# A change to a kernel

A Trainium2 kernel in Tile. Each change is traced through the code before it is run; then its result is given, and at the end why.

## The inputs

From the reference program:

~~~python
kernel_name = 'mk_rec_standalone_d1_rec_eca47e'
def setup_inputs(seed: int = 0):
    np.random.seed(seed)
    _w = jnp.asarray
    def _rec_inputs():
        import jax
        import jax.numpy as jnp
        _rk = jax.random.key(seed)
        r_x = -0.000520686 + 1.00062 * jax.random.normal(jax.random.fold_in(_rk, 1), (4096, 32, 16), jnp.float32)
        return r_x
    r_x = _rec_inputs()
    def _L0_rec_setup():
        import jax, jax.numpy as jnp
        import numpy as np
        EPS = 1e-05
        ROWS, FIELDS, EMB = (4096, 32, 16)
        def _batchnorm(h, gamma, beta):
            mean = jnp.mean(h, axis=(0, 2), keepdims=True)
            var = jnp.var(h, axis=(0, 2), keepdims=True)
            return (h - mean) * jax.lax.rsqrt(var + EPS) * gamma[None, :, None] + beta[None, :, None]
        def _cin_layer(out, x, W, b, gamma, beta):
            r, _, e = x.shape
            h = jnp.einsum('rne,rfe->rnfe', out, x).reshape(r, -1, e)
            h = jnp.einsum('rce,oc->roe', h, W) + b[None, :, None]
            return _batchnorm(h, gamma, beta)
        key = jax.random.key(seed)
        k = jax.random.split(key, 5)
        x = jax.random.normal(k[0], (ROWS, FIELDS, EMB), dtype=jnp.float32)
        W1 = jax.random.normal(k[1], (128, 1024), dtype=jnp.float32) * (1.0 / np.sqrt(1024))
        b1 = jax.random.normal(k[2], (128,), dtype=jnp.float32) * 0.01
        W2 = jax.random.normal(k[3], (128, 2048), dtype=jnp.float32) * (1.0 / np.sqrt(2048))
        b2 = jax.random.normal(k[4], (128,), dtype=jnp.float32) * 0.01
        g1 = jnp.ones((128,), jnp.float32)
        beta1 = jnp.zeros((128,), jnp.float32)
        g2 = jnp.ones((128,), jnp.float32)
        beta2 = jnp.zeros((128,), jnp.float32)
        return {'x': x, 'W1': W1, 'b1': b1, 'g1': g1, 'beta1': beta1, 'W2': W2, 'b2': b2, 'g2': g2, 'beta2': beta2}
    _L0_rec_all = _L0_rec_setup()
    _L0_rec_in = {k: v for k, v in _L0_rec_all.items() if k in ('W1', 'b1', 'g1', 'beta1', 'W2', 'b2', 'g2', 'beta2', )}
    del _L0_rec_all
    return {
        "r_x": r_x,
        "L0_rec_W1": _L0_rec_in["W1"],
        "L0_rec_b1": _L0_rec_in["b1"],
        "L0_rec_g1": _L0_rec_in["g1"],
        "L0_rec_beta1": _L0_rec_in["beta1"],
        "L0_rec_W2": _L0_rec_in["W2"],
        "L0_rec_b2": _L0_rec_in["b2"],
        "L0_rec_g2": _L0_rec_in["g2"],
        "L0_rec_beta2": _L0_rec_in["beta2"],
    }
~~~

## The kernel

This version passes the check below.

~~~python
from contextlib import ExitStack
import concourse.bass as bass
import concourse.tile as tile
from concourse import mybir
from concourse._compat import with_exitstack
FP = mybir.dt.float32
BF = mybir.dt.bfloat16
AF = mybir.ActivationFunctionType
ALU = mybir.AluOpType
AX = mybir.AxisListType
P = 128
ROWS, FIELDS, EMB = 4096, 32, 16
SITES = ROWS * EMB
T = 1024
NT = SITES // T
BLK = 512
KEEP = 64
EPS = 1e-5
OFF_A, OFF_B, OFF_D = (1, 1), (0, 5), (18, -3)
XROWS = 50
SB = 8
PARTS = [(0, 3), (48, 3), (96, 2)]
FIRST1, LAST1 = [512, 512], [512, 256, 256]
START, MID = 11, (20, 6)
FIRST2, LAST2 = [256, 256, 512], [512, 256, 256]
def fields(off):
    return [
        (off[0] + (2 * gh + gl) * off[1] + i) % FIELDS
        for gh in range(2) for i in range(FIELDS) for gl in range(2)
    ]
def pairs():
    a, b, d = (fields(o) for o in (OFF_A, OFF_B, OFF_D))
    c = b[64:] + b[:64]
    return [list(zip(*xy)) for xy in ((a, b), (a, d), (c, d), (b, d))]
SQUARES = next(m for m, c in enumerate(pairs()) if any(n == f for n, f in c))
def segments(first, last):
    found = []
    for t in range(NT):
        c = 0
        for w in first if t == 0 else last if t == NT - 1 else [T]:
            found.append((t, c, w))
            c += w
    return found
def blocks(w):
    return [slice(k, min(k + BLK, w)) for k in range(0, w, BLK)]
@with_exitstack
def tile_cin(ctx: ExitStack, tc: tile.TileContext, x, w1, w2, wl, bn, sel, out):
    nc = tc.nc
    const = ctx.enter_context(tc.tile_pool(name="const", bufs=1))
    dram = ctx.enter_context(tc.tile_pool(name="dram", bufs=1, space=bass.MemoryType.DRAM))
    psum = ctx.enter_context(tc.tile_pool(name="psum", bufs=4, space=bass.MemoryType.PSUM))
    xpool = ctx.enter_context(tc.tile_pool(name="xpool", bufs=4))
    rpool = ctx.enter_context(tc.tile_pool(name="rpool", bufs=9))
    ppool = ctx.enter_context(tc.tile_pool(name="ppool", bufs=2))
    qpool = ctx.enter_context(tc.tile_pool(name="qpool", bufs=4))
    zpool = ctx.enter_context(tc.tile_pool(name="zpool", bufs=5))
    ctx.enter_context(tc.manual_schedule())
    def ctile(name, shape, dtype=FP):
        return const.tile(shape, dtype, tag=name, name=name)
    def xat(t, row, col, dims):
        return bass.AP(x.tensor, x.offset + (t * XROWS + row) * T + col, dims)
    w1_sb = ctile("w1", [P, 4, P])
    w1m_sb = ctile("w1m", [P, 4, P])
    small = ctile("small", [P, 10 + SB])
    w2_sb = ctile("w2", [P, 16, P])
    sel_sb = ctile("sel", [KEEP, P + 8])
    wl1_sb = ctile("wl1", [P, P], BF)
    zeros = ctile("zeros", [P, BLK], BF)
    wl2_sb = ctile("wl2", [P, SB, P], BF)
    d1 = const.tile([P, ROWS // 2], FP, tag="d", name="d1")
    columns = [small[:, k : k + 1] for k in range(10 + SB)]
    (b1, g1, beta1, b2, g2, beta2, unequal), part, mine = columns[:7], columns[7:10], columns[10:]
    def pair_weights(m):
        if m == SQUARES:
            nc.vector.scalar_tensor_tensor(
                w1_sb[:, m, :], w1m_sb[:, m, :], unequal, w1_sb[:, m, :], ALU.mult, ALU.add
            )
        else:
            nc.vector.tensor_tensor(w1_sb[:, m, :], w1_sb[:, m, :], w1m_sb[:, m, :], ALU.add)
    def split(value, first, second, third, rest):
        nc.scalar.copy(first, value)
        yield
        nc.vector.tensor_tensor(rest, value, first, ALU.subtract)
        nc.scalar.copy(second, rest)
        yield
        nc.vector.tensor_tensor(third, rest, second, ALU.subtract)
    def leftover_weights():
        wl_sb = rpool.tile([P, T], FP, tag="r", name="wl")[:, : 4 * P].rearrange("p (a b c) -> p a b c", a=2, b=2)
        nc.gpsimd.dma_start(wl_sb, wl)
        yield
        w = rpool.tile([P, T], FP, tag="r", name="wlw")[:, : 2 * P].rearrange("p (a c) -> p a c", a=2)
        rest = rpool.tile([P, T], FP, tag="r", name="wlr")[:, : 2 * P].rearrange("p (a c) -> p a c", a=2)
        p = ppool.tile([P, 3, T], BF, tag="p3", name="wlp")[:, :, : 2 * P].rearrange("p k (a c) -> p k a c", a=2)
        nc.vector.tensor_tensor(w, wl_sb[:, :, 0, :], wl_sb[:, :, 1, :], ALU.add)
        yield from split(w, p[:, 0], p[:, 1], p[:, 2], rest)
        nc.vector.tensor_scalar(wl1_sb, p[:, 0, 0], part[0], None, ALU.mult)
        for k in (1, 2):
            nc.vector.scalar_tensor_tensor(wl1_sb, p[:, k, 0], part[k], wl1_sb, ALU.mult, ALU.add)
        for g in range(SB):
            if g == 2:
                yield
            nc.vector.tensor_scalar(wl2_sb[:, g, :], p[:, 2, 1], mine[g], None, ALU.mult)
        yield
    def keep_warm(n):
        ps = psum.tile([P, T], FP, tag="ps", name="warm")
        for _ in range(n):
            nc.tensor.matmul(ps[:, :BLK], zeros[:, :P], zeros, start=True, stop=True)
    count = {}
    def statistics(ps, w, stats):
        for b in blocks(w):
            n = count.get(id(stats), 0)
            nc.vector.bn_stats(stats[:, n, :], ps[:, b])
            count[id(stats)] = n + 1
    def sums(d, row, h):
        w = h.shape[1]
        nc.vector.tensor_reduce(
            d[:, row : row + w // EMB], h.rearrange("p (r e) -> p r e", e=EMB), AX.X, ALU.add
        )
    def batchnorm(stats, bias, gamma, beta, l):
        mv, ve, sd, r, rg, c, mean = (
            ctile(f"{n}{l}", [P, 2 if n == "mv" else 1]) for n in ("mv", "ve", "sd", "r", "rg", "c", "mean")
        )
        ss = ctile(f"ss{l}", [P, 3])
        nc.vector.bn_aggr(mv, stats.rearrange("p a b -> p (a b)"))
        nc.vector.tensor_scalar(ve, mv[:, 1:2], EPS, None, ALU.add)
        nc.scalar.activation(sd, ve, AF.Sqrt)
        nc.vector.tensor_scalar(mean, mv[:, 0:1], bias, -1.0, ALU.add, ALU.mult)
        nc.vector.reciprocal(r, sd)
        nc.vector.tensor_scalar(c, r, r, ve, ALU.mult, ALU.mult)
        nc.vector.tensor_scalar(rg, r, gamma, None, ALU.mult)
        nc.vector.tensor_scalar(c, c, -0.5, 1.5, ALU.mult, ALU.add)
        nc.vector.tensor_tensor(ss[:, 0:1], rg, c, ALU.mult)
        nc.vector.scalar_tensor_tensor(ss[:, 1:2], mean, ss[:, 0:1], beta, ALU.mult, ALU.add)
        return ss
    h = [dram.tile([KEEP, T], FP, tag=f"h{t}", name=f"h{t}") for t in range(NT)]
    segs = segments(FIRST1, LAST1)
    N = len(segs)
    stats1 = const.tile([P, sum(len(blocks(w)) for *_, w in segs), 6], FP, tag="stats", name="stats1")
    xs, zs, pss, ls, ps3, qs, ds = {}, {}, {}, {}, {}, {}, {}
    def load1(s):
        t, c0, w = segs[s]
        xt = xs[s] = xpool.tile([P, 4, T], FP, tag="x", name="xt")
        for k, off in ((2, OFF_B), (0, OFF_A), (3, OFF_D)):
            for gh in range(2):
                nc.sync.dma_start(
                    xt[KEEP * gh : KEEP * (gh + 1), k, :w],
                    xat(t, off[0] + 2 * gh * off[1], c0, [[T, FIELDS], [off[1] * T, 2], [1, w]]),
                )
    def load_leftover(t, c0, w):
        ls[t, c0] = [rpool.tile([P, T], FP, tag="r", name="l") for _ in range(2)]
        for k, l in enumerate(ls[t, c0]):
            nc.sync.dma_start(l[:, :w], xat(t, 16 * k, c0, [[XROWS * T, SB], [T, 16], [1, w]]))
    def leftover(t, c0, w):
        if t not in ps3:
            ps3[t] = ppool.tile([P, 3, T], BF, tag="p3", name="p3")
        p3 = ps3[t][:, :, c0 : c0 + w]
        l, m = (one[:, :w] for one in ls.pop((t, c0)))
        nc.vector.tensor_tensor(l, l, m, ALU.mult)
        yield from split(l, p3[:, 0], p3[:, 1], p3[:, 2], m)
    def spread(s, queue=nc.sync):
        t, c0, w = segs[s]
        q = qs[s] = qpool.tile([P, T], BF, tag="q", name="q")
        g = 16 * (t % SB)
        for k, (row, copies) in enumerate(PARTS):
            src = ps3[t - t % SB][g : g + 16, k, c0 : c0 + w]
            queue.dma_start(
                q[row : row + 16 * copies, :w], src.unsqueeze(1).to_broadcast([16, copies, w])
            )
    def turn(s):
        xt, w = xs[s], segs[s][2]
        nc.scalar.copy(xt[:KEEP, 1, :w], xt[KEEP:, 2, :w])
        nc.scalar.copy(xt[KEEP:, 1, :w], xt[:KEEP, 2, :w])
    def products1(s):
        xt, w = xs.pop(s), segs[s][2]
        zs[s] = []
        for u, (one, two) in enumerate(((0, slice(2, 4)), (3, slice(1, 3)))):
            z = zpool.tile([P, 2, T], FP, tag="z", name="z")
            if s == 0:
                for k in range(2):
                    pair_weights(2 * u + k)
                    nc.vector.tensor_tensor(z[:, k, :w], xt[:, one, :w], xt[:, two, :w][:, k, :], ALU.mult)
            else:
                nc.vector.tensor_tensor(
                    z[:, :, :w], xt[:, one, :w].unsqueeze(1).to_broadcast([P, 2, w]), xt[:, two, :w], ALU.mult
                )
            zs[s] += [z[:, 0, :], z[:, 1, :]]
    def matmul1(s):
        ps = pss[s] = psum.tile([P, T], FP, tag="ps", name="ps")
        for b in blocks(segs[s][2]):
            for m, z in enumerate(zs[s]):
                nc.tensor.matmul(ps[:, b], w1_sb[:, m, :], z[:, b], start=(m == 0), stop=False)
        del zs[s]
    def matmul1_leftover(s):
        t, c0, w = segs[s]
        ps, q, p3 = pss[s], qs.pop(s), ps3[t - t % SB][:, 2, c0 : c0 + w]
        for b in blocks(w):
            nc.tensor.matmul(ps[:, b], wl1_sb, q[:, b], start=False, stop=False)
            nc.tensor.matmul(ps[:, b], wl2_sb[:, t % SB, :], p3[:, b], start=False, stop=True)
    def finish1(s):
        t, c0, w = segs[s]
        ps = pss.pop(s)
        statistics(ps, w, stats1)
        kt = rpool.tile([P, T], FP, tag="r", name="kt")
        nc.scalar.activation(kt[:KEEP, :w], ps[:KEEP, :w], AF.Identity, bias=b1[:KEEP])
        nc.gpsimd.dma_start(h[t][:, c0 : c0 + w], kt[:KEEP, :w])
        half, odd = t // 2, t % 2
        if not odd and c0 == 0:
            ds[half] = rpool.tile([P, T], FP, tag="r", name="dt")
        nc.scalar.activation(
            ds[half][KEEP * odd : KEEP * (odd + 1), c0 : c0 + w], ps[KEEP:, :w], AF.Identity, bias=b1[KEEP:]
        )
    def sums1(s):
        t, c0, w = segs[s]
        if t % 2 and c0 + w == T:
            sums(d1, t // 2 * (T // EMB), ds.pop(t // 2))
    segs2 = segments(FIRST2, LAST2)
    N2 = len(segs2)
    bs, rs = {}, {}
    def load2(s):
        t, c0, w = segs2[s]
        bs[s] = xpool.tile([P, 4, T], FP, tag="x", name="b")
        nc.sync.dma_start(bs[s][:, :, :w], xat(t, 0, c0, [[0, 16], [T, FIELDS], [1, w]]))
        for i in range(4):
            r = rs[s, i] = rpool.tile([P, T], FP, tag="r", name="r")
            src = h[t][16 * i : 16 * (i + 1), c0 : c0 + w]
            nc.sync.dma_start(r[:, :w], src.unsqueeze(1).to_broadcast([16, 8, w]))
    one = ctile("one", [P, 1])
    nc.vector.memset(one, 1.0)
    nc.vector.memset(zeros, 0.0)
    nc.scalar.activation(one, one, AF.Sqrt)
    nc.gpsimd.dma_start(w1_sb[:, 0, :], w1[0, :, 0, :])
    nc.gpsimd.dma_start(w1m_sb[:, 0, :], w1[1, :, 0, :])
    nc.gpsimd.dma_start(w1_sb[:, 1:, :], w1[0, :, 1:, :])
    nc.gpsimd.dma_start(w1m_sb[:, 1:, :], w1[1, :, 1:, :])
    nc.gpsimd.dma_start(small, bn)
    weights = leftover_weights()
    next(weights)
    lead = len(FIRST1) + 2
    parts = [leftover(*segs[s]) for s in range(len(FIRST1))]
    for s in range(3):
        load1(s)
    for s in range(len(FIRST1)):
        load_leftover(*segs[s])
    load1(3)
    keep_warm(START)
    for s in range(lead):
        turn(s)
        products1(s)
        matmul1(s)
        if s < 2:
            next(weights)
            if s == 1:
                next(weights)
        if s >= 2:
            next(parts[0], None)
            next(parts[1], None)
    for p in parts:
        next(p, None)
    for s in range(lead, lead + 2):
        load1(s)
    for s in range(lead):
        spread(s, nc.gpsimd if s % 2 else nc.sync)
    load1(lead + 2)
    load_leftover(SB, 0, T)
    spread(lead)
    spread(lead + 1)
    turn(lead)
    products1(lead)
    next(weights, None)
    turn(lead + 1)
    for s in range(lead):
        matmul1_leftover(s)
        finish1(s)
        sums1(s)
    parts = leftover(SB, 0, T)
    for s in range(lead, N):
        t, c0, w = segs[s]
        if s + 3 < N:
            load1(s + 3)
        if t % SB == 0 and t + SB < NT:
            load_leftover(t + SB, 0, T)
            parts = leftover(t + SB, 0, T)
        if s + 2 < N:
            spread(s + 2)
        if 12 <= t < 20:
            m = 2 * (t - 12)
            nc.sync.dma_start(w2_sb[:, m : m + 2, :], w2[:, m : m + 2, :])
        if t == 20:
            nc.sync.dma_start(sel_sb, sel)
        if s == N - 2:
            load2(0)
        if s + 2 < N:
            turn(s + 2)
        if s + 1 < N:
            products1(s + 1)
        if t == 4 or t % SB in (1, 3, 5):
            next(parts, None)
        matmul1(s)
        matmul1_leftover(s)
        if s > lead:
            finish1(s - 1)
            sums1(s - 1)
    finish1(N - 1)
    keep_warm(MID[0])
    ss1 = batchnorm(stats1, b1, g1, beta1, 1)
    ssm = ctile("ssm", [KEEP, 4, 2])
    nc.vector.tensor_tensor(
        ssm,
        ss1[:KEEP, 0:2].unsqueeze(1).to_broadcast([KEEP, 4, 2]),
        sel_sb[:, P:].rearrange("p (i k) -> p i k", k=2),
        ALU.mult,
    )
    ps_ss = psum.tile([P, T], FP, tag="ps", name="ps_ss")
    nc.tensor.matmul(ps_ss[:, :8], sel_sb[:, :P], ssm.rearrange("p i k -> p (i k)"), start=True, stop=True)
    keep_warm(MID[1])
    ssa = ctile("ssa", [P, 4, 2])
    nc.vector.tensor_copy(ssa.rearrange("p i k -> p (i k)"), ps_ss[:, :8])
    def normalize(s, i):
        r, w = rs[s, i], segs2[s][2]
        nc.scalar.activation(r[:, :w], r[:, :w], AF.Identity, scale=ssa[:, i, 0:1], bias=ssa[:, i, 1:2])
    def unit2(s, i, g):
        w = segs2[s][2]
        ps, r, b = pss[s], rs[s, i], bs[s]
        z = zpool.tile([P, 2, T], FP, tag="z", name="z")
        nc.vector.tensor_tensor(
            z[:, :, :w], r[:, :w].unsqueeze(1).to_broadcast([P, 2, w]), b[:, 2 * g : 2 * g + 2, :w], ALU.mult
        )
        for j in range(2):
            m = 4 * i + 2 * g + j
            for k in blocks(w):
                nc.tensor.matmul(ps[:, k], w2_sb[:, m, :], z[:, j, k], start=(m == 0), stop=(m == 15))
    def sums2(s):
        t, c0, w = segs2[s]
        sums(d2, (t * T + c0) // EMB, pss.pop(s)[:, :w])
    for i in range(4):
        normalize(0, i)
    for s in range(N2):
        pss[s] = psum.tile([P, T], FP, tag="ps", name="ps")
        if s + 1 < N2:
            load2(s + 1)
        for i in range(4):
            for g in range(2):
                unit2(s, i, g)
            if s + 1 < N2:
                normalize(s + 1, i)
            if i == 1 and s >= 1:
                if s == 1:
                    d2 = const.tile([P, ROWS], FP, tag="d2", name="d2")
                    stats2 = const.tile(
                        [P, sum(len(blocks(w)) for *_, w in segs2), 6], FP, tag="stats", name="stats2"
                    )
                statistics(pss[s - 1], segs2[s - 1][2], stats2)
                sums2(s - 1)
            if s == 0 and i == 0:
                sums1(N - 1)
                direct = ctile("direct", [P, 2])
                for odd in range(2):
                    to = slice(KEEP * odd, KEEP * (odd + 1))
                    nc.vector.tensor_copy(direct[to, 0:1], ss1[KEEP:, 0:1])
                    nc.vector.tensor_scalar(direct[to, 1:2], ss1[KEEP:, 1:2], float(EMB), None, ALU.mult)
                nc.gpsimd.tensor_scalar(d1, d1, direct[:, 0:1], direct[:, 1:2], ALU.mult, ALU.add)
                for odd in range(2):
                    nc.gpsimd.dma_start(
                        out[:KEEP].rearrange("p (t o r) -> p t o r", o=2, r=T // EMB)[:, :, odd, :],
                        d1[KEEP * odd : KEEP * (odd + 1)].rearrange("p (t r) -> p t r", r=T // EMB),
                    )
    statistics(pss[N2 - 1], segs2[-1][2], stats2)
    ss2 = batchnorm(stats2, b2, g2, beta2, 2)
    sums2(N2 - 1)
    bs2 = ctile("bs2", [P, 1])
    nc.vector.scalar_tensor_tensor(bs2, b2, ss2[:, 0:1], ss2[:, 1:2], ALU.mult, ALU.add)
    nc.vector.tensor_scalar(ss2[:, 2:3], bs2, float(EMB), None, ALU.mult)
    c = 0
    for q, n in enumerate((256, 768, 1024, 1024, 1024)):
        o = d2[:, c : c + n]
        nc.vector.tensor_scalar(o, o, ss2[:, 0:1], ss2[:, 2:3], ALU.mult, ALU.add)
        (nc.sync if q % 2 == 0 else nc.scalar).dma_start(out[KEEP:, c : c + n], o)
        c += n
def kernel(**inputs):
    import numpy as np
    import concourse.bacc as bacc
    from concourse.bass_utils import run_bass_kernel_spmd
    x = np.asarray(inputs["r_x"])
    w1 = np.asarray(inputs["L0_rec_W1"])
    w2 = np.asarray(inputs["L0_rec_W2"])
    xt = x.reshape(NT, T // EMB, FIELDS, EMB).transpose(0, 2, 1, 3).reshape(NT, FIELDS, T)
    xt = np.concatenate([xt, xt[:, : XROWS - FIELDS]], axis=1)
    w1nf = w1.reshape(P, FIELDS, FIELDS).transpose(1, 2, 0)
    idx = np.array(pairs()).transpose(2, 1, 0)
    w1t = np.stack([w1nf[idx[0], idx[1]], w1nf[idx[1], idx[0]]])
    p = np.arange(P)
    i1 = np.concatenate([np.repeat(np.arange(16), copies) for _, copies in PARTS])
    k1 = np.concatenate([np.tile(np.arange(copies), 16) for _, copies in PARTS])
    wlt = np.stack([np.stack([w1nf[i, i + 16], w1nf[i + 16, i]], axis=1) for i in (i1, p % 16)], axis=1)
    w2t = np.ascontiguousarray(w2.reshape(P, 4, 16, 8, 4).transpose(2, 3, 1, 4, 0)).reshape(P, 16, P)
    rows = np.zeros((P, 4 + SB), np.float32)
    rows[:, 0] = [n != f for n, f in pairs()[SQUARES]]
    rows[p, 1 + k1] = 1.0
    rows[p, 4 + p // 16] = 1.0
    bn = np.stack(
        [np.asarray(inputs[f"L0_rec_{k}"]) for k in ("b1", "g1", "beta1", "b2", "g2", "beta2")], axis=1
    )
    bn = np.concatenate([bn, rows], axis=1)
    n = np.arange(KEEP)
    sel = np.zeros((KEEP, P + 8), np.float32)
    sel[:, :P] = n[:, None] % 16 == p // 8
    sel[:, P:] = n[:, None] // 16 == np.arange(8) // 2
    nc = bacc.Bacc("TRN2", target_bir_lowering=False, num_devices=1)
    arrays, args = {}, []
    for name, a in (("x", xt), ("w1", w1t), ("w2", w2t), ("wl", wlt), ("bn", bn), ("sel", sel)):
        a = np.ascontiguousarray(a)
        arrays[f"in_{name}"] = a
        args.append(
            nc.dram_tensor(f"in_{name}", a.shape, mybir.dt.from_np(a.dtype), kind="ExternalInput").ap()
        )
    out = nc.dram_tensor("out", (KEEP + P, ROWS), FP, kind="ExternalOutput").ap()
    with tile.TileContext(nc) as tc:
        tile_cin(tc, *args, out)
    r = run_bass_kernel_spmd(nc, [arrays], core_ids=[0])
    return np.ascontiguousarray(r.results[0]["out"].T)
~~~

## The check

Each version is built for the chip and then run in the instruction-level simulator with its race detector on. The run must end, and the outputs must be finite and agree with the reference within bounds. A version can fail by a data race, a semaphore race, a deadlock, NaN or inf, wrong values, a read of memory that it has not written, or a refusal by the build. The simulator fills memory that was never written with NaN and refuses most reads of bytes that still belong to an earlier tile. Tile gives a tile its slot at its first write; tiles of one tag take their slots in the order in which the code first writes them, while other ready work may be reordered; a deadlock over slots is found when the kernel is built.

## Change 1, to the kernel above

~~~diff
--- before.py
+++ after.py
@@ -49,8 +49,8 @@
     const = ctx.enter_context(tc.tile_pool(name="const", bufs=1))
     dram = ctx.enter_context(tc.tile_pool(name="dram", bufs=1, space=bass.MemoryType.DRAM))
     psum = ctx.enter_context(tc.tile_pool(name="psum", bufs=4, space=bass.MemoryType.PSUM))
-    xpool = ctx.enter_context(tc.tile_pool(name="xpool", bufs=4))
-    rpool = ctx.enter_context(tc.tile_pool(name="rpool", bufs=9))
+    xpool = ctx.enter_context(tc.tile_pool(name="xpool", bufs=5))
+    rpool = ctx.enter_context(tc.tile_pool(name="rpool", bufs=5))
     ppool = ctx.enter_context(tc.tile_pool(name="ppool", bufs=2))
     qpool = ctx.enter_context(tc.tile_pool(name="qpool", bufs=4))
     zpool = ctx.enter_context(tc.tile_pool(name="zpool", bufs=5))
@@ -116,20 +116,24 @@
         nc.vector.tensor_reduce(
             d[:, row : row + w // EMB], h.rearrange("p (r e) -> p r e", e=EMB), AX.X, ALU.add
         )
-    def batchnorm(stats, bias, gamma, beta, l):
+    def batchnorm(stats, bias, gamma, beta, l, summed=False):
         mv, ve, sd, r, rg, c, mean = (
             ctile(f"{n}{l}", [P, 2 if n == "mv" else 1]) for n in ("mv", "ve", "sd", "r", "rg", "c", "mean")
         )
-        ss = ctile(f"ss{l}", [P, 3])
+        ss = ctile(f"ss{l}", [P, 2])
         nc.vector.bn_aggr(mv, stats.rearrange("p a b -> p (a b)"))
         nc.vector.tensor_scalar(ve, mv[:, 1:2], EPS, None, ALU.add)
         nc.scalar.activation(sd, ve, AF.Sqrt)
         nc.vector.tensor_scalar(mean, mv[:, 0:1], bias, -1.0, ALU.add, ALU.mult)
+        if summed:
+            nc.vector.tensor_scalar(mean, mean, bias, float(EMB), ALU.add, ALU.mult)
+            sumbeta = ctile("sumbeta", [P, 1])
+            nc.vector.tensor_scalar(sumbeta, beta, float(EMB), None, ALU.mult)
+            beta = sumbeta
         nc.vector.reciprocal(r, sd)
         nc.vector.tensor_scalar(c, r, r, ve, ALU.mult, ALU.mult)
-        nc.vector.tensor_scalar(rg, r, gamma, None, ALU.mult)
-        nc.vector.tensor_scalar(c, c, -0.5, 1.5, ALU.mult, ALU.add)
-        nc.vector.tensor_tensor(ss[:, 0:1], rg, c, ALU.mult)
+        nc.vector.tensor_scalar(rg, r, gamma, -0.5, ALU.mult, ALU.mult)
+        nc.vector.scalar_tensor_tensor(ss[:, 0:1], c, -3.0, rg, ALU.add, ALU.mult)
         nc.vector.scalar_tensor_tensor(ss[:, 1:2], mean, ss[:, 0:1], beta, ALU.mult, ALU.add)
         return ss
     h = [dram.tile([KEEP, T], FP, tag=f"h{t}", name=f"h{t}") for t in range(NT)]
@@ -202,7 +206,7 @@
         statistics(ps, w, stats1)
         kt = rpool.tile([P, T], FP, tag="r", name="kt")
         nc.scalar.activation(kt[:KEEP, :w], ps[:KEEP, :w], AF.Identity, bias=b1[:KEEP])
-        nc.gpsimd.dma_start(h[t][:, c0 : c0 + w], kt[:KEEP, :w])
+        nc.sync.dma_start(h[t][:, c0 : c0 + w], kt[:KEEP, :w])
         half, odd = t // 2, t % 2
         if not odd and c0 == 0:
             ds[half] = rpool.tile([P, T], FP, tag="r", name="dt")
@@ -220,10 +224,14 @@
         t, c0, w = segs2[s]
         bs[s] = xpool.tile([P, 4, T], FP, tag="x", name="b")
         nc.sync.dma_start(bs[s][:, :, :w], xat(t, 0, c0, [[0, 16], [T, FIELDS], [1, w]]))
-        for i in range(4):
-            r = rs[s, i] = rpool.tile([P, T], FP, tag="r", name="r")
-            src = h[t][16 * i : 16 * (i + 1), c0 : c0 + w]
-            nc.sync.dma_start(r[:, :w], src.unsqueeze(1).to_broadcast([16, 8, w]))
+        r = rs[s] = xpool.tile([P, 4, T], FP, tag="x", name="r")
+        src = h[t].rearrange("(n i) c -> n i c", i=4)
+        if w == T:
+            src = src.rearrange("n i c -> n (i c)").unsqueeze(1).to_broadcast([16, 8, 4 * T])
+            nc.sync.dma_start(r.rearrange("p i c -> p (i c)"), src)
+        else:
+            for i in range(4):
+                nc.sync.dma_start(r[:, i, :w], src[:, i, c0 : c0 + w].unsqueeze(1).to_broadcast([16, 8, w]))
     one = ctile("one", [P, 1])
     nc.vector.memset(one, 1.0)
     nc.vector.memset(zeros, 0.0)
@@ -316,11 +324,11 @@
     ssa = ctile("ssa", [P, 4, 2])
     nc.vector.tensor_copy(ssa.rearrange("p i k -> p (i k)"), ps_ss[:, :8])
     def normalize(s, i):
-        r, w = rs[s, i], segs2[s][2]
+        r, w = rs[s][:, i], segs2[s][2]
         nc.scalar.activation(r[:, :w], r[:, :w], AF.Identity, scale=ssa[:, i, 0:1], bias=ssa[:, i, 1:2])
     def unit2(s, i, g):
         w = segs2[s][2]
-        ps, r, b = pss[s], rs[s, i], bs[s]
+        ps, r, b = pss[s], rs[s][:, i], bs[s]
         z = zpool.tile([P, 2, T], FP, tag="z", name="z")
         nc.vector.tensor_tensor(
             z[:, :, :w], r[:, :w].unsqueeze(1).to_broadcast([P, 2, w]), b[:, 2 * g : 2 * g + 2, :w], ALU.mult
@@ -365,15 +373,12 @@
                         d1[KEEP * odd : KEEP * (odd + 1)].rearrange("p (t r) -> p t r", r=T // EMB),
                     )
     statistics(pss[N2 - 1], segs2[-1][2], stats2)
-    ss2 = batchnorm(stats2, b2, g2, beta2, 2)
+    ss2 = batchnorm(stats2, b2, g2, beta2, 2, summed=True)
     sums2(N2 - 1)
-    bs2 = ctile("bs2", [P, 1])
-    nc.vector.scalar_tensor_tensor(bs2, b2, ss2[:, 0:1], ss2[:, 1:2], ALU.mult, ALU.add)
-    nc.vector.tensor_scalar(ss2[:, 2:3], bs2, float(EMB), None, ALU.mult)
     c = 0
     for q, n in enumerate((256, 768, 1024, 1024, 1024)):
         o = d2[:, c : c + n]
-        nc.vector.tensor_scalar(o, o, ss2[:, 0:1], ss2[:, 2:3], ALU.mult, ALU.add)
+        nc.vector.tensor_scalar(o, o, ss2[:, 0:1], ss2[:, 1:2], ALU.mult, ALU.add)
         (nc.sync if q % 2 == 0 else nc.scalar).dma_start(out[KEEP:, c : c + n], o)
         c += n
 def kernel(**inputs):
@@ -402,9 +407,12 @@
     )
     bn = np.concatenate([bn, rows], axis=1)
     n = np.arange(KEEP)
+    order = np.concatenate([n % 4 * 16 + n // 4, np.arange(KEEP, P)])
+    w1t, wlt = w1t[..., order], wlt[..., order]
+    bn[:, :3] = bn[order, :3]
     sel = np.zeros((KEEP, P + 8), np.float32)
-    sel[:, :P] = n[:, None] % 16 == p // 8
-    sel[:, P:] = n[:, None] // 16 == np.arange(8) // 2
+    sel[:, :P] = n[:, None] // 4 == p // 8
+    sel[:, P:] = n[:, None] % 4 == np.arange(8) // 2
     nc = bacc.Bacc("TRN2", target_bir_lowering=False, num_devices=1)
     arrays, args = {}, []
     for name, a in (("x", xt), ("w1", w1t), ("w2", w2t), ("wl", wlt), ("bn", bn), ("sel", sel)):
~~~

### Trace

1. The hunks in order.
- Pools: `xpool` goes from 4 to 5 slots of [P,4,T] fp32; `rpool` goes from 9 to 5 slots of [P,T] fp32, all of tag "r".
- `batchnorm`: `ss` shrinks to [P,2], a `summed` branch adds `sumbeta`, and the Newton correction is refactored.
- `finish1`: the store to `h[t]` moves from the gpsimd queue to sync.
- `load2`: the four "r" tiles become one tile of tag "x" in `xpool`; `h[t]` is viewed as `(n i) c`.
- `normalize` and `unit2` index `rs[s][:, i]`.
- Tail: `bs2` is gone and the output affine reads `ss2[:, 1:2]`.
- Host: the first 64 output channels of `w1t`, `wlt` and `bn[:, :3]` are permuted, and `sel` changes to match.

2. Space. An "x" slot is 4*1024*4 = 16 KiB per partition and an "r" slot is 4 KiB. Before: 4*16 + 9*4 = 100 KiB. After: 5*16 + 5*4 = 100 KiB. In `const`, `sumbeta` replaces `bs2` and `ss` gets no larger. The sum does not grow, so no refusal comes from space.

3. Tag "r" at the start. Do five slots hold what is live in layer 1? First writes in code order:
- `next(weights)` runs to the first yield, where `nc.gpsimd.dma_start(wl_sb, wl)` writes "wl". Slot 1.
- `for s in range(len(FIRST1)): load_leftover(*segs[s])` runs with `FIRST1 = [512, 512]`, so twice, and each call makes two tiles through `for _ in range(2)`. Four "l" tiles are written by sync DMAs. Slots 2 to 5.
- In the loop at s=0, `if s < 2: next(weights)` runs `nc.vector.tensor_tensor(w, wl_sb[:, :, 0, :], wl_sb[:, :, 1, :], ALU.add)`. This is the first write of "wlw", the sixth tile.
The old nine slots held "wlw" and then "wlr" as the seventh with room over.

4. Which of the five can be freed before "wlw" is written? "wl" is read by that very `tensor_tensor`, so it is released only after it. For l(0,0) the accessors are inside `leftover`: the in-place multiply `nc.vector.tensor_tensor(l, l, m, ALU.mult)`, then `nc.scalar.copy(first, value)`, then the subtract into `m`, and so on. `next(parts[0], None)` is reached only under `if s >= 2`, after the `next(weights)` calls of s=0 and s=1. The same holds for the pair of segment 1. In code order no slot is released ahead of "wlw".

5. Could other ready work be moved forward and free an "l" tile? The multiply needs no new tile and could in principle go early. The next instruction, `nc.scalar.copy(p3[:, 0], l)`, is the first write of the tile "p3" in `ppool`. "wlp" has the same tag "p3", and its first write is `nc.scalar.copy(first, value)` with value `w`, which comes earlier in the code. Tiles of one tag are first written in code order, so "p3" must follow "wlp", and "wlp" needs `w`. Both tiles of a pair remain in use past that copy: `l` is read by it, and `m` is written as `rest` after it. Segment 1 uses the same `ps3[0]` tile, so its pair waits as well. The cycle is complete: "wlw" needs a slot, four slots need "p3" to be written, "p3" needs "wlp", "wlp" needs "wlw"; the fifth slot needs "wlw" directly. Besides, `tc.manual_schedule()` is in force, which gives even less ground to expect reordering. No order of these instructions lets "wlw" get a slot.

6. Is the count inflated by some tile never written? "wl" is written by its DMA before the loads, and each `l` is written by the `nc.sync.dma_start(l[:, :w], ...)` line. All five are real first writes. Width 512 does not help, since each tile is allocated as [P, T] and takes one whole slot.

7. Tag "x" with five slots. Loads 0 to 3 take four and load 4 the fifth; later loads reuse slots after `products1` pops. `load2(0)` at s = N-2 adds two tiles while only the x tile of N-1 is outstanding, which makes three. `load2(1)` brings the layer 2 count to four, and `load2(2)` takes the fifth and then one from segment 0, which `unit2(0, ...)` has finished reading. No cycle here.

8. `h` layout. Row 4n+i now holds channel `n % 4 * 16 + n // 4` of the row number, that is 16i+n. `r[:, i]` on partition 8n+k reads row 4n+i, channel 16i+n, as before. For w == T the view "n (i c)" is four contiguous rows, giving [16, 8, 4096] against a destination of [128, 4096]; the partition comes from dim 0 of the SBUF side. For w < T each of four DMAs writes [128, w]. `sel[:, :P]` is row//4 == p//8 and `sel[:, P:]` is row%4 == i, which route the scale of row 4n+i to partition 8n+k, column i. `b1`, `g1` and `beta1` are permuted alike, and channels 64 to 127, which feed `d1`, stay put. Values agree.

9. `batchnorm` arithmetic. (c-3) * (-0.5*r*gamma) = r*gamma*(1.5-0.5c), the old scale. With `summed`, `mean` is -(mv+b), then (mean+b)*16 = -16*mv, and the shift is -16*mv*scale + 16*beta. The old shift was 16*(b*scale - (mv+b)*scale + beta), which is equal. `sumbeta` is written before it is read.

10. The `h` store on sync sits behind loads already issued and ahead of later ones. It needs only the activation into `kt`, which depends on earlier loads and matmuls, so it closes no cycle of its own. The DMA page of the Trainium skill says that a reader must wait on the writer's completion semaphore whatever the queue; the reads in `load2` are tracked accesses to the same `h[t]` tile, for which Tile generates that wait.

11. Weighing. The permutation, the algebra and the "x" tag hold. The "r" tag does not: six tiles must be live at the first step of `leftover_weights` after its load, with five slots, and step 5 shows that reordering cannot break the cycle. It does not depend on timing, and a slot deadlock is found while the kernel is built, before any value or race can be checked. The forecast is a deadlock at the first write of "wlw".

Verdict before the run: it deadlocks (chance of passing: 4 in 100).

### Result

The version deadlocked.

~~~text
DeadlockException: Deadlock detected!
Tile wlw_230 (needed by I-233, InstTensorTensor from kernel.py::94) is waiting for a slot of tag 'r' of pool 'rpool' (bufs=5); all of that tag's slots are held by l_186, l_187, l_190, l_191, wl_163.
If the tiles on a line above must be live at the same time, raise bufs= for their tag or give some of them another tag.
  line 425, in kernel: with tile.TileContext(nc) as tc:
~~~

## Trying a fix

Steps 3 to 5 found this: "wlw_230" is the sixth tile of tag 'r', and `bufs=5` is spent on "wl_163" and the four "l" tiles. The weights must split without new slots; the halves of "wl" can hold the sum and then the rest, keeping the space total.

~~~diff
--- before.py
+++ after.py
@@ -89,6 +89,5 @@
         nc.gpsimd.dma_start(wl_sb, wl)
         yield
-        w = rpool.tile([P, T], FP, tag="r", name="wlw")[:, : 2 * P].rearrange("p (a c) -> p a c", a=2)
-        rest = rpool.tile([P, T], FP, tag="r", name="wlr")[:, : 2 * P].rearrange("p (a c) -> p a c", a=2)
+        w, rest = wl_sb[:, :, 0, :], wl_sb[:, :, 1, :]
         p = ppool.tile([P, 3, T], BF, tag="p3", name="wlp")[:, :, : 2 * P].rearrange("p k (a c) -> p k a c", a=2)
         nc.vector.tensor_tensor(w, wl_sb[:, :, 0, :], wl_sb[:, :, 1, :], ALU.add)
~~~

The sum overwrites its own first input at the same addresses, and `rest` overwrites the second input only after the sum has read it. In code order the start then holds exactly five "r" tiles. Later code holds at most two "l" tiles, one "dt" and one "kt", counted in code order, and "wl" is free before the next leftover load. Pool sizes stay put. The main risk is an error in the untested wide `load2` copy that the deadlock hid. Chance of passing: 88 in 100.

The patched version passed the check.

The pass confirms that the start fits five "r" slots once `w` and `rest` reuse "wl"; the patched version was not run on a chip. The patch cures the fault for the check. It gives up no part of the change, and the values of "wl" that it overwrites are read by nothing after the sum. A sixth slot in `rpool`, which was not tried, would be another place to mend, at 4 KiB per partition: "wlw" would take it, and "wlr" could take that of "wl" after the sum. The other hunks passed together, so none is proven alone.

## Why change 1 failed

The rule is that tiles of one tag share its `bufs` slots, and a new tile gets one at its first write, in code order, once a slot is free: one not yet taken, or one whose tile has had its last use. The check's text states the order and the time of first write, and the message shows the shared slots. Nine slots protected these lines before the change, since the start-up tiles fitted without waiting for a release.

On a chip. The build stops while the instructions are being ordered, so no program exists and nothing reaches a chip.

The trace in hindsight. Steps 3 to 5 decided it, and they hold. Step 5's remark on `tc.manual_schedule()` is a guess about the builder, but the cycle does not rest on it. The result settles the doubt about reordering. The patched version keeps the merged `r` tile, the `h` permutation and the refactored `batchnorm`, so its pass supports steps 7 to 10 in the simulator.

To carry over. When a change moves tiles out of a tag and cuts its `bufs`, recount every other user of that tag, the start-up ones included, and look for a first write that finds every slot held by tiles whose last uses must themselves come after that write.
